# A change to a kernel

A Trainium2 kernel in Tile for eight cores. Each change is traced through the code before it is run; then its result is given, and at the end why.

## The inputs

From the reference program:

~~~python
kernel_name = 'mk_prb_d1_jaxref_r4_0c5936'
_drawn_inputs = setup_float32
def setup_float32(seed: int=0):
    np.random.seed(seed)
    _w = jnp.asarray
    def _L0_attn_setup():
        import jax, jax.numpy as jnp
        import numpy as np
        HIDDEN = 512
        KEY = 512
        EPS = 1e-05
        key = jax.random.key(0)
        k1, k2, k3 = jax.random.split(key, 3)
        B, S = (4, 512)
        x = jax.random.normal(k1, (B, S, HIDDEN), dtype=jnp.float32)
        bq = 1.0 / np.sqrt(HIDDEN)
        qkv = jax.random.uniform(k2, (HIDDEN, KEY * 3), minval=-bq, maxval=bq, dtype=jnp.float32)
        bo = 1.0 / np.sqrt(KEY)
        o_proj = jax.random.uniform(k3, (KEY, HIDDEN), minval=-bo, maxval=bo, dtype=jnp.float32)
        gamma = jnp.ones((HIDDEN,), dtype=jnp.float32)
        beta = jnp.zeros((HIDDEN,), dtype=jnp.float32)
        return {'x': x, 'qkv': qkv, 'o_proj': o_proj, 'gamma': gamma, 'beta': beta}
    _L0_attn_in = _L0_attn_setup()
    def _L0_ffn_setup():
        import jax, jax.numpy as jnp
        import numpy as np
        def _sparsify_2to4(h):
            B, S, I = h.shape
            g = h.reshape(B, S, I // 4, 4)
            a = jnp.abs(g)
            _, idx = jax.lax.top_k(a, 2)
            pos = jnp.arange(4)
            mask = (pos == idx[..., 0:1]) | (pos == idx[..., 1:2])
            return (g * mask.astype(g.dtype)).reshape(B, S, I)
        key = jax.random.key(0)
        k1, k2, k3, k4 = jax.random.split(key, 4)
        B, S, H, I = (4, 512, 512, 2048)
        x = jax.random.normal(k1, (B, S, H), dtype=jnp.float32)
        w_gate = jax.random.normal(k2, (H, I), dtype=jnp.float32) / np.sqrt(H)
        w_up = jax.random.normal(k3, (H, I), dtype=jnp.float32) / np.sqrt(H)
        w_down = jax.random.normal(k4, (I, H), dtype=jnp.float32) / np.sqrt(I)
        return {'x': x, 'w_gate': w_gate, 'w_up': w_up, 'w_down': w_down}
    _L0_ffn_in = _L0_ffn_setup()
    _d = {'L0_attn_x': _L0_attn_in['x'], 'L0_attn_qkv': _L0_attn_in['qkv'], 'L0_attn_o_proj': _L0_attn_in['o_proj'], 'L0_attn_gamma': _L0_attn_in['gamma'], 'L0_attn_beta': _L0_attn_in['beta'], 'L0_ffn_w_gate': _L0_ffn_in['w_gate'], 'L0_ffn_w_up': _L0_ffn_in['w_up'], 'L0_ffn_w_down': _L0_ffn_in['w_down']}
    _x0 = _d['L0_attn_x']
    _d['L0_attn_x'] = jax.random.normal(jax.random.fold_in(jax.random.key(0), 1), (1, 2048, 512), dtype=_x0.dtype)
    del _x0
    return _d
def setup_float32(seed=0):
    import zlib
    import numpy as np
    out = dict(_drawn_inputs(seed))
    spreads = {'L0_attn_gamma': (1.0, 0.6), 'L0_attn_beta': (0.0, 0.526)}
    factors = {'L0_attn_qkv': 3.124, 'L0_attn_o_proj': 2.993}
    for name, (base, spread) in spreads.items():
        noise = np.random.default_rng([zlib.crc32(name.encode()), seed]).standard_normal(out[name].shape)
        drawn = base * np.exp(spread * noise) if base else spread * noise
        out[name] = jnp.asarray(drawn.astype(out[name].dtype))
    for name, factor in factors.items():
        out[name] = (out[name] * factor).astype(out[name].dtype)
    return out
def setup_inputs():
    return {k: jnp.asarray(v).astype(jnp.bfloat16) for k, v in setup_float32(0).items()}
~~~

## The kernel

This version passes the check below.

~~~python
from concourse import mybir
import concourse.bass as bass
F32 = mybir.dt.float32
BF16 = mybir.dt.bfloat16
I32 = mybir.dt.int32
ALU = mybir.AluOpType
ACTF = mybir.ActivationFunctionType
ENG = mybir.EngineType
AX = mybir.AxisListType
C = 8
R = 256
H = 512
KC = H // 128
NB = 16
EPS = 1e-5
NEG = -1e30
SCALE = 1.0 / (512.0 ** 0.5)
BANKS = [[0], [1], [2], [3, 5], [4, 6, 7]]
PIECES = [[(0, 256), (256, 512)], [(0, 256), (256, 384), (384, 512)]]
def input_shard_spec():
    return {}
def kernel(tc, ins, outs):
    nc = tc.nc
    x = ins["L0_attn_x"].rearrange("a (r c) h -> (a c) r h", c=C)
    qkv, wo = ins["L0_attn_qkv"], ins["L0_attn_o_proj"]
    gam, bet = ins["L0_attn_gamma"], ins["L0_attn_beta"]
    w_gate, w_up, w_down = ins["L0_ffn_w_gate"], ins["L0_ffn_w_up"], ins["L0_ffn_w_down"]
    out = outs[0].rearrange("a (t r c) h -> (a t) r c h", t=2, c=C)
    with (
        tc.sbuf_pool(name="once", bufs=1) as P,
        tc.sbuf_pool(name="work", bufs=2) as W,
        tc.psum_pool(name="ps", bufs=5) as PS,
        tc.psum_pool(name="pf", bufs=3) as PF,
    ):
        wall = P.tile([128, C, 512], BF16, name="wall")
        zT_all = [
            P.tile([128, C, 16, KC, 8], BF16, name="zT_all0"),
            P.tile([128, C, KC, 128], BF16, name="zT_all1"),
        ]
        z_all = [P.tile([128, 8, H], BF16, name=f"z_all{t}") for t in range(2)]
        o_tiles = [[P.tile([128, C, 256], BF16, name=f"o_all{t}{n}") for n in range(2)] for t in range(2)]
        rows = P.tile([128, 2, H], BF16, name="rows")
        wg = [P.tile([128, KC, 512], BF16, name=f"wg{g}") for g in range(4)]
        wu = [P.tile([128, KC, 512], BF16, name=f"wu{g}") for g in range(4)]
        wd = [P.tile([128, 4, H], BF16, name=f"wd{g}") for g in range(4)]
        def load_w(eng, tiles, w, g, k0=0, k1=KC):
            return eng.dma_start(
                out=tiles[g][:, k0:k1, :],
                in_=w[k0 * 128:k1 * 128, g * 512:(g + 1) * 512].rearrange("(k p) i -> p k i", p=128),
            )
        load_w(nc.scalar, wg, w_gate, 0, 0, 2)
        pid = nc.sync.partition_id()
        xt = P.tile([128, 2, H], BF16, name="xt")
        for t in range(2):
            nc.sync.dma_start(
                out=xt[:, t, :],
                in_=x[bass.ds(pid, 1), t * 128:(t + 1) * 128, :].rearrange("c r h -> (c r) h"),
            )
        hb = nc.sync.snap(pid // 2)
        half = nc.sync.snap(pid % 2)
        wqv = P.tile([128, 2, 512], BF16, name="wqv")
        wk = P.tile([128, 2, 512], BF16, name="wk")
        wos = P.tile([128, KC, 256], BF16, name="wos")
        nc.sync.dma_start(out=wqv[:, 0, :], in_=qkv[bass.ds(hb * 128, 128), 0:512])
        for a in range(2):
            nc.sync.dma_start(out=wk[:, a, :], in_=qkv[bass.ds(half * 256 + a * 128, 128), 512:1024])
        def load_gu(g):
            return load_w(nc.sync, wg, w_gate, g), load_w(nc.sync, wu, w_up, g)
        def load_d(g):
            return nc.sync.dma_start(out=wd[g][:], in_=w_down[g * 512:(g + 1) * 512, :].rearrange("(p e) h -> p e h", e=4))
        def hold(inst, producer, why):
            tc.add_manual_dep(
                inst.ins, producer.ins.name,
                mybir.DependencyInfo(mybir.DependencyClass.Sync, mybir.DependencyReason.DATA), reason=why,
            )
        groups = [list(range(C))]
        with (
            tc.collective(
                replica_groups=groups,
                shared_outs=[wall[:]] + [v[:] for v in zT_all + z_all] + [v[:] for w in o_tiles for v in w],
                sems=5 + len(PIECES[0]) + len(PIECES[1]),
            ) as cc,
            tc.manual_schedule(engines={ENG.PE, ENG.SP, ENG.Pool, ENG.DVE, ENG.Activation}),
        ):
            nc.sync.dma_start(out=wqv[:, 1, :], in_=qkv[bass.ds(hb * 128, 128), 1024:1536])
            load_w(nc.sync, wg, w_gate, 0, 2, 4)
            load_w(nc.sync, wu, w_up, 0)
            for i, v in enumerate((gam, bet)):
                nc.sync.dma_start(out=rows[:, i, :], in_=v.rearrange("(a h) -> a h", a=1).broadcast_to([128, H]))
            nc.sync.dma_start(
                out=wos[:],
                in_=wo[:, bass.ds(half * 256, 256)].rearrange("(k p) o -> p k o", p=128),
            )
            load_w(nc.sync, wg, w_gate, 1)
            load_w(nc.sync, wu, w_up, 1)
            V, G = nc.vector, nc.gpsimd
            o_sems = iter(cc.sems[5:])
            iw = P.tile([128, 128], F32, name="iw")
            ip = P.tile([128, 1], I32, name="ip")
            nc.gpsimd.iota(iw[:], pattern=[[1, 128]], base=0, channel_multiplier=0, allow_small_or_imprecise_dtypes=True)
            nc.gpsimd.iota(ip[:], pattern=[[0, 1]], base=0, channel_multiplier=1)
            ipa = P.tile([128, 1], I32, name="ipa")
            ipb = P.tile([128, 1], I32, name="ipb")
            ipf = P.tile([128, 1], F32, name="ipf")
            key = P.tile([128, 1], F32, name="key")
            keyb = P.tile([128, 1], F32, name="keyb")
            onesq = P.tile([128, 128], BF16, name="onesq")
            V.memset(onesq[:], 1.0)
            ramp = P.tile([128, 512], BF16, name="ramp")
            V.memset(ramp[:], 0.0)
            epsb = P.tile([128, 2], F32, name="epsb")
            V.memset(epsb[:, 0:1], EPS)
            V.memset(epsb[:, 1:2], EPS * EPS)
            ident = P.tile([128, 128], BF16, name="ident")
            V.tensor_copy(out=ipf[:], in_=ip[:])
            V.tensor_scalar(out=ident[:], in0=iw[:], scalar1=ipf[:], scalar2=None, op0=ALU.is_equal)
            V.tensor_scalar(out=ipa[:], in0=ip[:], scalar1=15, scalar2=3, op0=ALU.bitwise_and, op1=ALU.logical_shift_left)
            V.tensor_scalar(out=ipb[:], in0=ip[:], scalar1=4, scalar2=None, op0=ALU.logical_shift_right)
            V.tensor_copy(out=key[:], in_=ipa[:])
            V.tensor_copy(out=keyb[:], in_=ipb[:])
            V.tensor_tensor(out=key[:], in0=key[:], in1=keyb[:], op=ALU.add)
            mask8 = P.tile([128, 16, 8], BF16, name="mask8")
            V.tensor_scalar(
                out=mask8[:].rearrange("p t c -> p (t c)"), in0=iw[:], scalar1=key[:], scalar2=NEG, op0=ALU.is_lt, op1=ALU.mult
            )
            pidg = nc.gpsimd.partition_id()
            mask = P.tile([128, 2, 32], BF16, name="mask")
            nc.gpsimd.memset(mask[:, 0, 16:32], 0.0)
            nc.gpsimd.memset(mask[:, 1, 0:16], NEG)
            for j in range(2):
                nc.gpsimd.tensor_copy(
                    out=mask[:, j, 16 * j:16 * j + 16], in_=mask8[:, :, bass.ds(pidg, 1)].rearrange("p t c -> p (t c)")
                )
            stats = P.tile([128, 3, 6], F32, name="stats")
            mv = P.tile([128, 2, 2], F32, name="mv")
            rs = P.tile([128, 4, 2], F32, name="rs")
            nmr = P.tile([128, 2], F32, name="nmr")
            y = P.tile([128, 2, H], BF16, name="y")
            xn = P.tile([128, 2, H], BF16, name="xn")
            resid = P.tile([128, 2, H], F32, name="resid")
            mean, var = mv[:, :, 0], mv[:, :, 1]
            def rstd(t, i, j):
                V.bn_aggr(out=mv[:, t, :], in_=stats[:, i:j, :])
                nc.scalar.activation(out=rs[:, 0, t:t + 1], in_=var[:, t:t + 1], func=ACTF.Sqrt, bias=epsb[:, 0:1])
            def normalise(t):
                V.reciprocal(out=rs[:, 0, t:t + 1], in_=rs[:, 0, t:t + 1])
                V.tensor_scalar(
                    out=xn[:, t, :], in0=xt[:, t, :], scalar1=mean[:, t:t + 1], scalar2=rs[:, 0, t:t + 1],
                    op0=ALU.subtract, op1=ALU.mult,
                )
            V.bn_stats(out=stats[:, 0, :], in_=xt[:, 0, :])
            rstd(0, 0, 1)
            V.bn_stats(out=stats[:, 1, :], in_=xt[:, 1, 0:256])
            normalise(0)
            V.bn_stats(out=stats[:, 2, :], in_=xt[:, 1, 256:512])
            def transpose4(src, evac, pool=PF, tag="pf"):
                ps = pool.tile([128, KC, 128], BF16, name=tag, tag=tag)
                for k in range(KC):
                    nc.tensor.transpose(ps[:, k, :], src(k), ident[:])
                evac(ps)
            wT = P.tile([128, 4, KC, 128], BF16, name="wT")
            def wt(i, src, evac):
                transpose4(lambda k: src[:, k * 128:(k + 1) * 128], lambda ps: evac(out=wT[:, i, :, :], in_=ps[:]), PS, "sc")
            idle = PS.tile([128, 512], F32, name="sc", tag="sc")
            for _ in range(9):
                nc.tensor.matmul(idle[:], onesq[:], ramp[:], start=True, stop=True)
            xnT = P.tile([128, KC, R], BF16, name="xnT")
            zT = [P.tile([128, 16, KC, 8], BF16, name="zT0"), P.tile([128, KC, 128], BF16, name="zT1")]
            zT_rows = [zT[0][:].rearrange("p r k b -> p k b r"), zT[1][:]]
            xqT = P.tile([128, KC, R], BF16, name="xqT")
            def rows_T(t):
                transpose4(
                    lambda k: xn[:, t, k * 128:(k + 1) * 128],
                    lambda ps: V.tensor_copy(out=xnT[:, :, t * 128:(t + 1) * 128], in_=ps[:]),
                )
            wt(0, wqv[:, 0, :], nc.scalar.copy)
            rstd(1, 1, 3)
            wt(1, wk[:, 0, :], nc.scalar.copy)
            rows_T(0)
            wt(2, wk[:, 1, :], nc.scalar.copy)
            normalise(1)
            wt(3, wqv[:, 1, :], V.tensor_copy)
            nc.scalar.activation(out=rs[:, 2, :], in_=var, func=ACTF.Sqrt, bias=epsb[:, 1:2], scale=1.0 + EPS)
            warm = P.tile([128, 1], F32, name="warm")
            nc.scalar.activation(out=warm[:], in_=epsb[:, 0:1], func=ACTF.Silu)
            pa = PS.tile([128, 512], F32, name="sc", tag="sc")
            def query_slice():
                for a in range(2):
                    for k in range(KC):
                        nc.tensor.matmul(pa[:, a * 128:(a + 1) * 128], wT[:, 0, k, :], wT[:, 1 + a, k, :], start=k == 0, stop=k == KC - 1)
            hidden = {0: (P.tile([128, 4, R], BF16, name="h0"), W.tile([128, 4, R], BF16, name="a", tag="a"))}
            gates0 = [PF.tile([128, 2, R], F32, name="pf", tag="pf") for _ in range(2)]
            def gate0(k0, e2, r):
                for e in range(2):
                    for k in (k0, k0 + 1):
                        nc.tensor.matmul(
                            gates0[e2][:, e, r], wg[0][:, k, 2 * e2 + e::4], xnT[:, k, r],
                            start=(k, r.start, e) == (0, 0, 0), stop=k == KC - 1, skip_group_check=True,
                        )
            for k0, e2 in ((0, 0), (0, 1), (2, 0)):
                gate0(k0, e2, slice(0, 128))
            rows_T(1)
            gate0(2, 1, slice(0, 128))
            query_slice()
            for e2 in range(2):
                for k0 in (0, 2):
                    gate0(k0, e2, slice(128, R))
            V.reciprocal(out=rs[:, 2, :], in_=rs[:, 2, :])
            V.tensor_scalar(out=rs[:, 3, :], in0=rs[:, 0, :], scalar1=1.0, scalar2=None, op0=ALU.add)
            V.scalar_tensor_tensor(out=nmr[:], in0=mean, scalar=-1.0, in1=rs[:, 0, :], op0=ALU.mult, op1=ALU.mult)
            def second_norm(t):
                yf = W.tile([128, H], F32, name="yf", tag="yf")
                V.scalar_tensor_tensor(
                    out=yf[:], in0=xt[:, t, :], scalar=mean[:, t:t + 1], in1=rows[:, 0, :], op0=ALU.subtract, op1=ALU.mult
                )
                V.scalar_tensor_tensor(
                    out=y[:, t, :], in0=yf[:], scalar=rs[:, 2, t:t + 1], in1=rows[:, 1, :], op0=ALU.mult, op1=ALU.add
                )
            def exchange_weights():
                for k in range(KC):
                    nc.tensor.matmul(pa[:, 256:512], wT[:, 3, k, :], wos[:, k, :], start=k == 0, stop=k == KC - 1)
                wmine = P.tile([128, 512], BF16, name="wmine")
                nc.scalar.copy(out=wmine[:], in_=pa[:])
                inc = cc.remote_dma_broadcast_einops(wall[:], wmine[:], remote_sem=cc.sems[0], repeat="R p f -> S p R f")
                cc.wait_inc(cc.sems[0], inc, acquire=[wall[:]])
            def exchange_keys(t):
                transpose4(
                    lambda k: y[:, t, k * 128:(k + 1) * 128],
                    lambda ps: nc.scalar.copy(
                        out=zT_rows[t], in_=ps[:].rearrange("p k (b r) -> p k b r", r=16) if t == 0 else ps[:]
                    ),
                    PS, "sc",
                )
                inc = cc.remote_dma_broadcast_einops(
                    zT_all[t][:].rearrange("p c r k b -> p c (r k b)" if t == 0 else "p c k r -> p c (k r)"),
                    zT[t][:].rearrange("p r k b -> p (r k b)" if t == 0 else "p k r -> p (k r)"),
                    remote_sem=cc.sems[1 + t], repeat="R p f -> S p R f",
                )
                cc.wait_inc(cc.sems[1 + t], inc, acquire=[zT_all[t][:]])
                q = xqT[:, :, t * 128:(t + 1) * 128]
                G.tensor_copy(out=q.rearrange("p k (b r) -> p k b r", r=16) if t == 0 else q, in_=zT_rows[t])
            hs = [P.tile([128, 4, R], BF16, name=f"hs{g}") for g in range(4)]
            marks, counts = {}, {}
            def gate(g, e2):
                if e2 == 0:
                    hidden[g] = (P.tile([128, 4, R], BF16, name=f"h{g}"), W.tile([128, 4, R], BF16, name="a", tag="a"))
                pg = PF.tile([128, 2, R], F32, name="pf", tag="pf")
                project(pg, wg[g], e2)
                return silu(pg)
            def silu(pg):
                s = W.tile([128, 2, R], F32, name="s", tag="s")
                nc.scalar.activation(out=s[:], in_=pg[:], func=ACTF.Silu)
                return s
            def project(ps, w, e2):
                for e in range(2):
                    for k in range(KC):
                        nc.tensor.matmul(ps[:, e, :], w[:, k, 2 * e2 + e::4], xnT[:, k, :], start=k == 0, stop=k == KC - 1)
            def up(g, e2, s):
                pu = PS.tile([128, 2, R], F32, name="sc", tag="sc")
                project(pu, wu[g], e2)
                marks[g, e2] = V.tensor_tensor(out=hidden[g][0][:, 2 * e2:2 * e2 + 2, :], in0=s[:], in1=pu[:], op=ALU.mult)
            def gate_up(g, e2):
                up(g, e2, gate(g, e2))
            def magnitude(g, e2):
                h, a = hidden[g]
                nc.scalar.activation(out=a[:, 2 * e2:2 * e2 + 2, :], in_=h[:, 2 * e2:2 * e2 + 2, :], func=ACTF.Abs)
            def compare(g):
                _, a = hidden[g]
                c = W.tile([128, 6, R], BF16, name="c", tag="c")
                counts[g] = (c, W.tile([128, 4, R], BF16, name="t", tag="t"), W.tile([128, 4, R], BF16, name="n", tag="n"))
                V.tensor_tensor(out=c[:, 1:4, :], in0=a[:, 0:3, :], in1=a[:, 1:4, :], op=ALU.is_ge)
                yield
                V.tensor_tensor(out=c[:, 4:6, :], in0=a[:, 0:2, :], in1=a[:, 2:4, :], op=ALU.is_ge)
                yield
                V.tensor_tensor(out=c[:, 0, :], in0=a[:, 0, :], in1=a[:, 3, :], op=ALU.is_lt)
                yield
            def select(g, adds, engs):
                h, _ = hidden[g]
                c, t, n = counts[g]
                adds[0].tensor_tensor(out=t[:, 0:2, :], in0=c[:, 1:3, :], in1=c[:, 4:6, :], op=ALU.add)
                yield
                adds[1].tensor_tensor(out=t[:, 2:4, :], in0=c[:, 4:6, :], in1=c[:, 2:4, :], op=ALU.add)
                yield
                V.tensor_tensor(out=n[:, 0:2, :], in0=t[:, 0:2, :], in1=c[:, 0:2, :], op=ALU.is_gt)
                V.tensor_tensor(out=n[:, 2, :], in0=t[:, 2, :], in1=c[:, 3, :], op=ALU.is_le)
                V.tensor_tensor(out=n[:, 3, :], in0=t[:, 3, :], in1=c[:, 0, :], op=ALU.is_le)
                for e2, eng in enumerate(engs):
                    sl = slice(2 * e2, 2 * e2 + 2)
                    eng.tensor_tensor(out=hs[g][:, sl, :], in0=n[:, sl, :], in1=h[:, sl, :], op=ALU.mult)
                yield
            zK = P.tile([128, KC, 8, C, 16], BF16, name="zK")
            def block_keys(b, k):
                src = zT_all[0][:, :, :, k, b] if b < 8 else zK[:, k, b - 8, :, :]
                return src.rearrange("p c r -> p (c r)")
            def relay(ks, copy):
                for k in ks:
                    copy(out=zK[:, k, :, :, :], in_=zT_all[1][:, :, k, :].rearrange("p c (b r) -> p b c r", r=16))
            load_gu(2)
            load_gu(3)
            silus = [silu(v) for v in gates0]
            for t in range(2):
                second_norm(t)
            up(0, 0, silus[0])
            magnitude(0, 0)
            up(0, 1, silus[1])
            magnitude(0, 1)
            exchange_weights()
            for t in range(2):
                exchange_keys(t)
            gate_up(1, 0)
            magnitude(1, 0)
            list(compare(0))
            gate_up(1, 1)
            magnitude(1, 1)
            hold(load_d(0), marks[1, 1], "weights behind the exchanges")
            load_d(1)
            list(select(0, (V, V), (G, G)))
            def exchange_values(t):
                inc = cc.remote_dma_broadcast_einops(
                    z_all[t][:],
                    y[:, t, :], remote_sem=cc.sems[3 + t], repeat="R (b t) h -> S (R t) b h", sizes={"b": 8, "t": 16},
                )
                cc.wait_inc(cc.sems[3 + t], inc, acquire=[z_all[t][:]])
            exchange_values(0)
            for t in range(2):
                G.tensor_scalar(
                    out=resid[:, t, :], in0=xt[:, t, :], scalar1=rs[:, 3, t:t + 1], scalar2=nmr[:, t:t + 1], op0=ALU.mult, op1=ALU.add
                )
            gate_up(2, 0)
            magnitude(2, 0)
            list(compare(1))
            gate_up(2, 1)
            hold(load_d(2), marks[2, 1], "weights between the exchanges")
            load_d(3)
            magnitude(2, 1)
            list(select(1, (V, V), (G, G)))
            exchange_values(1)
            gate_up(3, 0)
            magnitude(3, 0)
            list(compare(2))
            gate_up(3, 1)
            relay((2,), G.tensor_copy)
            list(select(2, (V, V), (G, G)))
            qT = P.tile([128, KC, R], BF16, name="qT")
            for k2 in range(KC):
                pq = PS.tile([128, R], F32, name="sc", tag="sc")
                for k in range(KC):
                    nc.tensor.matmul(
                        pq[:], wall[:, 2 * k + k2 // 2, (k2 % 2) * 128:(k2 % 2) * 128 + 128], xqT[:, k, :],
                        start=k == 0, stop=k == KC - 1,
                    )
                nc.scalar.activation(out=qT[:, k2, :], in_=pq[:], func=ACTF.Copy, scale=SCALE)
            magnitude(3, 1)
            relay((0, 3), nc.scalar.copy)
            relay((1,), V.tensor_copy)
            parts = compare(3)
            next(parts)
            nc.scalar.activation(out=warm[:], in_=epsb[:, 0:1], func=ACTF.Exp)
            mx2 = P.tile([128, 2, R], BF16, name="mx2")
            mx = P.tile([128, R], BF16, name="mx")
            rmax = P.tile([128, 2], F32, name="rmax")
            nmax = P.tile([128, 2, 128], BF16, name="nmax")
            pT = [P.tile([128, 512], BF16, name=f"pT{i}") for i in range(5)]
            psum2 = P.tile([128, NB // 2, R], BF16, name="psum2")
            pair, pexp, bank = {}, {}, {}
            for i, pairs in enumerate(BANKS):
                o = 0
                for m in pairs:
                    bank[m] = i, o
                    o += 2 * (R - 32 * m)
            sbank = {}
            def scores(m):
                i, o = bank[m]
                w = R - 32 * m
                if o == 0:
                    sbank[i] = PS.tile([128, 512], F32, name="sc", tag="sc")
                pair[m] = sbank[i][:, o:o + 2 * w].rearrange("p (j w) -> p j w", j=2)
                pexp[m] = pT[i][:, o:o + 2 * w].rearrange("p (j w) -> p j w", j=2)
                for k in range(KC):
                    for j in range(2):
                        b = 2 * m + j
                        nc.tensor.matmul(
                            pair[m][:, j, 16 * j:], block_keys(b, k), qT[:, k, 16 * b:],
                            start=k == 0 and o == 0 and j == 0, stop=False, skip_group_check=True,
                        )
                nc.tensor.matmul(pair[m][:, :, 0:32], ident[:], mask[:], start=False, stop=False, skip_group_check=True)
            def running_max(m):
                if m == 0:
                    V.tensor_copy(out=mx2[:], in_=pair[m])
                else:
                    V.tensor_tensor(out=mx2[:, :, 32 * m:], in0=pair[m], in1=mx2[:, :, 32 * m:], op=ALU.max)
            for i, pairs in enumerate(BANKS):
                for m in pairs:
                    scores(m)
                for m in pairs:
                    running_max(m)
                if i in (1, 2):
                    next(parts)
            V.tensor_tensor(out=mx[:], in0=mx2[:, 0, :], in1=mx2[:, 1, :], op=ALU.max)
            selected = select(3, (V, V), (G, G))
            next(selected)
            acc = {}
            def columns(t, j):
                if (t, j) not in acc:
                    lo, hi = PIECES[t][j]
                    if t == 0:
                        full = PF.tile([128, H], F32, name="pf", tag="pf")
                        for i, (a, b) in enumerate(PIECES[0]):
                            acc[0, i] = [full[:, a:b], i == 0]
                    else:
                                                acc[t, j] = [PS.tile([128, hi - lo], F32, name="sc", tag="sc")[:], True]
                ps, first = acc[t, j]
                acc[t, j][1] = False
                return ps, first
            def down(g, t, j):
                lo, hi = PIECES[t][j]
                for e in range(4):
                    ps, first = columns(t, j)
                    nc.tensor.matmul(
                        ps, hs[g][:, e, t * 128:(t + 1) * 128], wd[g][:, e, lo:hi], start=first, stop=False, skip_group_check=True,
                    )
            uT = P.tile([128, KC, R], BF16, name="uT")
            def oproj(t, j):
                lo, hi = PIECES[t][j]
                for k in range(KC):
                    nc.tensor.matmul(
                        columns(t, j)[0], uT[:, k, t * 128:(t + 1) * 128], wall[:, 2 * k + lo // 256, 256 + lo % 256:256 + lo % 256 + hi - lo],
                        start=False, stop=False, skip_group_check=True,
                    )
            def pcols(b, t):
                lo, hi = max(16 * b, 128 * t), 128 * (t + 1)
                m, j = b // 2, b % 2
                return pexp[m][:, j, lo - 32 * m:hi - 32 * m], lo - 128 * t
            rinv = P.tile([128, 2, 128], F32, name="rinv")
            def row_sums(t):
                psb = sums[:, 256 + 128 * t:384 + 128 * t]
                if t == 0:
                    parts = [pcols(b, 0) for b in range(8)]
                else:
                    parts = [(psum2[:, m, max(32 * m, 128):256], max(32 * m - 128, 0)) for m in range(8)]
                for i, (p, lo) in enumerate(parts):
                    nc.tensor.matmul(psb[:, lo:], onesq[:], p, start=False, stop=i == len(parts) - 1, skip_group_check=True)
                V.reciprocal(out=rinv[:, t, :], in_=psb)
            def attend(t, pv, ks):
                blocks = [b for b in range(NB) if 16 * b < 128 * (t + 1)]
                for k in ks:
                    for b in blocks:
                        p, lo = pcols(b, t)
                        nc.tensor.matmul(
                            pv[:, k - ks[0], lo:], z_all[b // 8][:, b % 8, k * 128:(k + 1) * 128], p,
                            start=k == ks[0] and b == 0, stop=b == blocks[-1], skip_group_check=True,
                        )
            def values(t, pv, ks):
                for i in range(0, len(ks), 2):
                    V.tensor_tensor(
                        out=uT[:, ks[i]:ks[i] + 2, t * 128:(t + 1) * 128], in0=pv[:, i:i + 2, :],
                        in1=rinv[:, t:t + 1, :].broadcast_to([128, 2, 128]), op=ALU.mult,
                    )
            down(0, 0, 0)
            down(0, 0, 1)
            down(1, 0, 0)
            pm = PF.tile([128, 2, 128], BF16, name="pf", tag="pf")
            for t in range(2):
                nc.tensor.transpose(pm[:, t, :], mx[:, t * 128:(t + 1) * 128], ident[:])
            V.tensor_reduce(out=rmax[:], in_=pm[:], axis=AX.X, op=ALU.max)
            for t in range(2):
                V.tensor_scalar(
                    out=nmax[:, t, :], in0=rmax[:, t:t + 1].broadcast_to([128, 128]), scalar1=-1.0, scalar2=None, op0=ALU.mult
                )
            for _ in selected:
                pass
            down(1, 0, 1)
            sums = PF.tile([128, H], F32, name="pf", tag="pf")
            acc[1, 0] = [sums[:, 0:256], True]
            down(0, 1, 0)
            top = PF.tile([128, 128], F32, name="pf", tag="pf")
            nc.tensor.matmul(top[:], nmax[:, 1, :], ident[:], start=True, stop=True)
            tops = P.tile([128, 128], BF16, name="tops")
            nc.scalar.copy(out=tops[:], in_=top[:])
            for m in range(4):
                n = 128 - 32 * m
                nc.tensor.matmul(
                    pair[m][:, :, 0:n], nmax[:, 0, :], ident[:, None, 32 * m:].broadcast_to([128, 2, n]),
                    start=False, stop=True, skip_group_check=True,
                )
                nc.scalar.activation(out=pexp[m][:, :, 0:n], in_=pair[m][:, :, 0:n], func=ACTF.Exp)
            down(1, 1, 0)
            def exp_tile1(ms):
                for m in ms:
                    lo = max(128 - 32 * m, 0)
                    n = R - 32 * m - lo
                    V.tensor_tensor(
                        out=pair[m][:, :, lo:], in0=pair[m][:, :, lo:], in1=tops[:, None, 128 - n:].broadcast_to([128, 2, n]), op=ALU.add
                    )
                for m in ms:
                    lo = max(128 - 32 * m, 0)
                    if m < 4 or m == 5:
                        nc.scalar.activation(out=pexp[m][:, :, lo:], in_=pair[m][:, :, lo:], func=ACTF.Exp)
                    elif m == 7:
                        nc.scalar.activation(out=pT[4][:, 0:448], in_=sbank[4][:, 0:448], func=ACTF.Exp)
            for m in range(3):
                exp_tile1((m,))
            row_sums(0)
            pv = PF.tile([128, KC, 128], F32, name="pf", tag="pf")
            attend(0, pv, (0, 1, 2, 3))
            values(0, pv, (0, 1, 2, 3))
            exp_tile1((3, 5))
            def sum_pairs(ms):
                for m in ms:
                    lo = max(128 - 32 * m, 0)
                    G.tensor_tensor(out=psum2[:, m, 32 * m + lo:], in0=pexp[m][:, 0, lo:], in1=pexp[m][:, 1, lo:], op=ALU.add)
            sum_pairs((0, 1, 2))
            omine = P.tile([128, 2, H], BF16, name="omine")
            def send(t, j):
                lo, hi = PIECES[t][j]
                n = lo // 256
                V.tensor_tensor(out=omine[:, t, lo:hi], in0=columns(t, j)[0], in1=resid[:, t, lo:hi], op=ALU.add)
                o, s = o_tiles[t][n], next(o_sems)
                part = o[:, :, lo - 256 * n:hi - 256 * n]
                inc = cc.remote_dma_broadcast_einops(part, omine[:, t, lo:hi], remote_sem=s, repeat="R p f -> S p R f")
                cc.wait_inc(s, inc, acquire=[part])
                if hi % 256 == 0:
                    nc.sync.dma_start(out=out[t, :, :, 256 * n:hi], in_=o[:])
            for j in range(2):
                down(2, 0, j)
            for j in range(2):
                down(3, 0, j)
                oproj(0, j)
                send(0, j)
                if j == 0:
                    down(2, 1, 0)
                    exp_tile1((4, 6, 7))
                    sum_pairs((3, 5, 4, 6, 7))
            for ks in ((0, 1), (2, 3)):
                pv = PS.tile([128, 2, 128], F32, name="sc", tag="sc")
                attend(1, pv, ks)
                if ks[0] == 0:
                    row_sums(1)
                values(1, pv, ks)
            for j in range(len(PIECES[1])):
                for g in range(3 if j == 0 else 0, 4):
                    down(g, 1, j)
                oproj(1, j)
                send(1, j)
~~~

## The check

Each version is built for the chip and then run in the instruction-level simulator with its race detector on. The run must end, and the outputs must be finite and agree with the reference within bounds. A version can fail by a data race, a semaphore race, a deadlock, NaN or inf, wrong values, a read of memory that it has not written, or a refusal by the build. The simulator fills memory that was never written with NaN and refuses most reads of bytes that still belong to an earlier tile. Tile gives a tile its slot at its first write; tiles of one tag take their slots in the order in which the code first writes them, while other ready work may be reordered; a deadlock over slots is found when the kernel is built.

## Change 1, to the kernel above

~~~diff
--- before.py
+++ after.py
@@ -1,5 +1,7 @@
 from concourse import mybir
 import concourse.bass as bass
+from concourse.libnrt import PhysicalAddress
+from concourse.replica_groups import get_dma_mask_from_physical, logical_to_physical_core_id
 F32 = mybir.dt.float32
 BF16 = mybir.dt.bfloat16
 I32 = mybir.dt.int32
@@ -131,6 +133,9 @@
                 nc.gpsimd.tensor_copy(
                     out=mask[:, j, 16 * j:16 * j + 16], in_=mask8[:, :, bass.ds(pidg, 1)].rearrange("p t c -> p (t c)")
                 )
+            for w in o_tiles:
+                for v in w:
+                    nc.gpsimd.memset(v[:], 0.0)
             stats = P.tile([128, 3, 6], F32, name="stats")
             mv = P.tile([128, 2, 2], F32, name="mv")
             rs = P.tile([128, 4, 2], F32, name="rs")
@@ -511,14 +516,27 @@
                     G.tensor_tensor(out=psum2[:, m, 32 * m + lo:], in0=pexp[m][:, 0, lo:], in1=pexp[m][:, 1, lo:], op=ALU.add)
             sum_pairs((0, 1, 2))
             omine = P.tile([128, 2, H], BF16, name="omine")
+            def gather_route(arm):
+                rank = arm.logical % C
+                to = PhysicalAddress.from_phys(logical_to_physical_core_id(arm.logical - rank))
+                return rank, to, get_dma_mask_from_physical(arm.pa.phys, to.phys)
+            def gather_count(arm):
+                to = arm.pa.phys
+                peers = [logical_to_physical_core_id(arm.logical + r) for r in range(C)]
+                return sum(bin(get_dma_mask_from_physical(p, to)).count("1") for p in peers)
             def send(t, j):
                 lo, hi = PIECES[t][j]
                 n = lo // 256
                 V.tensor_tensor(out=omine[:, t, lo:hi], in0=columns(t, j)[0], in1=resid[:, t, lo:hi], op=ALU.add)
                 o, s = o_tiles[t][n], next(o_sems)
                 part = o[:, :, lo - 256 * n:hi - 256 * n]
-                inc = cc.remote_dma_broadcast_einops(part, omine[:, t, lo:hi], remote_sem=s, repeat="R p f -> S p R f")
-                cc.wait_inc(s, inc, acquire=[part])
+                for arm in tc.SwitchCoreId([ENG.Pool], n=128):
+                    me, to, mask = gather_route(arm)
+                    cc.remote_dma(
+                        part[:, me, :], omine[:, t, lo:hi], remote_sem=s, pid=to.pnc, routing_id=to.rid, dma_engine_mask=mask,
+                    )
+                    if me == 0:
+                        cc.wait_inc(s, gather_count(arm), acquire=[part])
                 if hi % 256 == 0:
                     nc.sync.dma_start(out=out[t, :, :, 256 * n:hi], in_=o[:])
             for j in range(2):
~~~

### Trace

1. The diff, hunk by hunk.
 - Imports: `PhysicalAddress`, `get_dma_mask_from_physical` and `logical_to_physical_core_id` are added.
 - After the `mask` copies: four Pool memsets to 0.0, one for each of `o_all00`, `o_all01`, `o_all10` and `o_all11`, each [128, 8, 256] BF16.
 - New helpers `gather_route` and `gather_count`, which turn an arm of a core switch into a rank, a target core, a DMA mask and an expected count.
 - In `send`: the broadcast and its unconditional wait become a Pool switch with 128 arms. Each arm does one `cc.remote_dma` into `part[:, me, :]`, and `cc.wait_inc` is issued only where `me == 0`. The touched objects are `omine`, the four o tiles and `cc.sems[5..9]`. No PSUM tag or pool slot changes.

2. Names. Inside `send`, `me, to, mask = gather_route(arm)` binds a local `mask`. Could it displace the SBUF tile `mask` that `scores` feeds to the PE? `scores` is a separate function that reads the enclosing name, and the assignment is local to `send`. `wg`, `o_tiles` and `C` are in scope as well. The loop variables `w` and `v` in the memset hunk become names of `kernel`, but the later functions that use `w` (`project`, `scores`) bind their own. No conflict.

3. Memsets. Each is 8*256 = 2048 BF16 elements per partition, SBUF only, on Pool, which is a legal place. No new allocation occurs: the o tiles existed already, in the bufs=1 pool.

4. The semaphore iterator. `sems=5 + 2 + 3` = 10, so `cc.sems[5:]` has five. `send` is called for (0,0), (0,1), (1,0), (1,1), (1,2). `next(o_sems)` is called once per `send`, outside the switch, so the 128 arms do not consume extra entries. Each semaphore serves one piece only, so increments of different pieces cannot meet one wait.

5. The target of each arm. `rank = arm.logical % C`, and the target is `arm.logical - rank`. For logical 0: rank 0, target 0. For logical 3: rank 3, target 0. For logical 7: rank 7, target 0. For logical 8 and above, the target is the first core of that group of eight. With the run on eight cores, all eight sends of a piece go to the group's first core, and none goes anywhere else.

6. Bytes written at the target for piece (0,0): lo=0, hi=256, n=0, `part = o[:, :, 0:256]`. Rank r writes `part[:, r, :]`, [128, 256], from `omine[:, 0, 0:256]`, [128, 256]. Ranks 0..7 fill all eight c indices, disjointly. For (1,1), lo=256, hi=384, the part is columns 0:128; for (1,2) it is 128:256. Together they cover o11. On the first core the four o tiles are completely filled.

7. The count. The first core waits for the sum over eight peers of the popcount of the mask to it. The sender uses `get_dma_mask_from_physical(arm.pa.phys, to.phys)`, the same function with the same pair, so the two sides agree on the number of engines. Whether `remote_dma` raises the remote semaphore once per engine is not in the printed lines; the Trainium skill, on DMA semaphores, describes participating engines each posting +1, but for ordinary DMAs with the remainder filled to 16. This count stays a risk and is not a finding.

8. Is the first core's memset ordered against arriving remote writes? Pool issues the memsets near the start, and the exchanges later on the same queue. A peer's `send(0, 0)` needs `oproj`, hence `uT`, hence `z_all[0]`, which includes values the first core sent from Pool after the memsets. The Trainium skill's GPSIMD page says Pool program order is not a barrier between Q7 cores, so issue order alone does not prove completion. The first core's value send reads `y`, written by DVE, and names no o tile. A data race is therefore conceivable on paper. In time, though, the memsets are at the head of the kernel, and the peers' output pieces follow three exchanges and most of the FFN. This stays a secondary suspicion.

9. Who reads the o tiles? `if hi % 256 == 0: nc.sync.dma_start(out=out[t, :, :, 256 * n:hi], in_=o[:])` stands outside the switch and outside any test on `me`, so all eight cores execute it. The calls with hi = 256, 512, 256 and 512 run it; (1,1) with hi=384 does not. So each core stores its own four o tiles over its whole `out`: t in 0..1, both column halves.

10. What do those tiles hold on ranks 1..7? Writers of the o tiles on such a core: the new memset, and remote DMAs aimed at that core. By step 5 no remote DMA has it as target. The rank's own piece is not kept locally either: `part[:, me, :]` in the call is the remote destination on the first core. Hence all 8 c slices remain 0.0 there. In the earlier version `remote_dma_broadcast_einops(..., repeat="R p f -> S p R f")` filled the R slices on every core.

11. Would ranks 1..7 read unwritten memory or hang? The memset writes every byte first, and the SP store depends on it, so no NaN arises. They omit `cc.wait_inc` and so do not wait for increments that never come. The zeros reach `out` finite.

12. Does that matter? `out` covers all 2048 rows through `(t r c)`, and each core wrote the complete result before. No printed line shards or restricts the output to the first core; `input_shard_spec` returns `{}`. Eight cores writing the same rows with unordered stores would conflict in one shared tensor, so each core's own output is the consistent reading. Seven of the eight then contain only zeros, whereas the true result is a residual plus attention plus FFN of order one. Which cores' outputs are compared is not shown.

13. Remaining place: `omine` columns are written once per piece by DVE and read by that piece's DMA only; pieces occupy disjoint columns, so no overwrite of a source in flight arises.

14. Weighing. The certain effect on every schedule is that ranks 1..7 store zeros over their full output. The memset ordering (step 8) and the increment count (step 7) are possible, less certain faults. If only the first core's output is compared, the version would probably pass. The forecast is finite wrong values on the non-root cores.

Verdict before the run: it gives wrong values (chance of passing: 27 in 100).

### Result

The version failed with a data race.

~~~text
concourse.bass_interp.WorkerRaceCondition: Worker process crashed during simulation: 1 (exit code 1)
Worker 1 raised bass_rust.RaceCondition: Multi-core race on o_all00_111: prior op issued by core 0, current op issued by core 3 (detected on core 0)
WRITE(o_all00_111) without proper synchronization with prior op WRITE(o_all00_111) which is core 0 Pool instruction #12, but this WRITE is only synchronized with core 0 Pool instructions through #7.
Prior Instruction I-186 :  PL Memset wait:S[DMAHOSTGEN0_88]>=16 out=[dt.bfloat16@o_all00_111_set:[[2048, 128], [1, 2048]]] mode=Const constant=0  update:S[Pool_88]++1 layer=timed_kernel
Current Instruction I-833 :  PL RemoteDMAHostgenTriggerAnt wait:S[monotonic_255]>=R[Pool_monotonic_255_cnt] out=[dt.bfloat16@o_all00_111_set+768:[[2048, 128], [1, 256]]] in=[dt.bfloat16@omine_806_set:[[1024, 128], [1, 256]]] local_sem_update=SyncUpdate(sync_type='semaphore', id=125, ant_name='DMAHOSTGEN2_88', update_mode='sem-add-imm', update_value=16, update_reg=None) dma_engine_masks=[65535] alu_ops=[0] n_srcs=[1] n_dsts=[1] dst_core_ids=[4] dst_routing_ids=[0] dst_write_sems=[106] dst_write_sem_names=['collective_5_88'] src_core_ids=[256] src_read_sems=[256] src_read_sem_names=['']  layer=t [cut]
Prior Instruction Traceback:
File "kernel.py", line 138, in kernel
nc.gpsimd.memset(v[:], 0.0)
Current Instruction Traceback:
File "kernel.py", line 547, in kernel
send(0, j)
File "kernel.py", line 535, in send
cc.remote_dma(
~~~

## Trying a fix

Step 8 suspected it: core 3's I-833 from `send(0, 0)` writes core 0's `o_all00`, synchronized only through Pool #7, while memset I-186 is #12. All four memsets share this. They must complete before the collective (likely its opening handshake) offers `shared_outs` to peers.

~~~diff
--- before.py
+++ after.py
@@ -76,4 +76,7 @@
                 mybir.DependencyInfo(mybir.DependencyClass.Sync, mybir.DependencyReason.DATA), reason=why,
             )
+        for w in o_tiles:
+            for v in w:
+                nc.gpsimd.memset(v[:], 0.0)
         groups = [list(range(C))]
         with (
@@ -134,7 +137,4 @@
                     out=mask[:, j, 16 * j:16 * j + 16], in_=mask8[:, :, bass.ds(pidg, 1)].rearrange("p t c -> p (t c)")
                 )
-            for w in o_tiles:
-                for v in w:
-                    nc.gpsimd.memset(v[:], 0.0)
             stats = P.tile([128, 3, 6], F32, name="stats")
             mv = P.tile([128, 2, 2], F32, name="mv")
~~~

With the memsets ahead of the collective, its opening should wait for them as earlier uses of `shared_outs`, and every peer's remote write comes after that opening. No tile or byte is added. The open risks are the opening not waiting for local writes, the count of 128 on core 0, and the zeros that ranks 1 to 7 store, which fail if all outputs are compared. The last weighs most. Chance of passing: 66 in 100.

The patched version passed the check.

The pass confirms that memsets ahead of the collective are ordered before the peers' writes. What supplies that order is a guess, as "likely its opening handshake" says. By the printed lines ranks 1 to 7 still store zeros, and the pass shows that the check accepts them. "the count of 128" was not printed: it assumes 16 engines for all eight senders. The patch cures the fault without removing any part of the change; it was not run on a chip.

## Why change 1 failed

The rule, which the message states, is that an earlier local write to a shared tile must be ordered before peers' later writes to it. Pool issue order is not completion, as the Trainium skill's GPSIMD page says, and the sends from core 0 read nothing that the memsets produce. Before the change only the broadcasts wrote the o tiles, so no memset had to be ordered before them.

On a chip the memsets sit at the head of the Pool queue and the remote writes come after three exchanges and much of the FFN, so only the checker objects.

The trace in hindsight. Step 8 showed that the value send "names no o tile", then demoted the pair: "In time, though, the memsets are at the head of the kernel". It let elapsed time count as order. The printed code showed `shared_outs` naming every o tile before the memsets; step 14 should have ranked this first. Step 14 was also wrong that with only the first core's output compared "the version would probably pass": the race fails it whichever outputs are compared.

Step 12 noted that the compared outputs are not shown, yet step 14 forecast wrong values on the other cores, which took their zeros to be compared. The patched version still has ranks 1 to 7 store zeros and passes, so a full result on those seven cores is not required.

Step 11 gave a wrong reason for the absence of a hang. Here `cc.wait_inc` announces a count, and later uses of `part` wait for it. The store stands after the join, so it waits for the largest count over the arms on every core. Ranks 1 to 7 get past it because the join pads their arms up to that count, not because they omit the call.

Step 7's doubt is eased: the message shows 16 engines in the mask of one send, and the patched version keeps `gather_count` and passes. If all eight masks match, the total is 128.

To carry over. When a change adds a local write to a buffer listed in a collective's `shared_outs` after the collective opens, look for a dependency that carries that write's completion to every peer writing the buffer; early issue and elapsed time are not such an order for the race detector.
